# A change to a kernel

A Trainium2 kernel in Tile for eight cores. Each change is traced through the code before it is run; then its result is given, and at the end why.

## The inputs

From the reference program:

~~~python
kernel_name = 'mk_cond_resid_d4_seqx_r2_f6d737'
~~~

The reference program's inputs, by name, type and shape, before any split over the cores:

~~~text
x: bfloat16 [8, 512, 512]
cond_1024: bfloat16 [8, 512]
L0_cond_W_z: bfloat16 [512, 512]
L0_cond_U_z: bfloat16 [512, 512]
L0_cond_C_z: bfloat16 [512, 512]
L0_cond_b_z: bfloat16 [512]
L0_cond_W_r: bfloat16 [512, 512]
L0_cond_U_r: bfloat16 [512, 512]
L0_cond_C_r: bfloat16 [512, 512]
L0_cond_b_r: bfloat16 [512]
L0_cond_W: bfloat16 [512, 512]
L0_cond_U: bfloat16 [512, 512]
L0_cond_C: bfloat16 [512, 512]
L0_cond_b: bfloat16 [512]
L1_cond_conv_b: bfloat16 [512]
L1_cond_Wp: bfloat16 [512, 128]
L1_cond_bp: bfloat16 [128]
L1_cond_Ws: bfloat16 [512, 64]
L1_cond_bs: bfloat16 [64]
L1_cond_A_log: bfloat16 [64]
L1_cond_dt_log: bfloat16 [64]
L1_cond_Wo: bfloat16 [64, 512]
L1_cond_bo: bfloat16 [512]
L2_cond_W: bfloat16 [512, 1024]
L2_cond_b: bfloat16 [512]
L2_cond_alpha: bfloat16 [512]
L3_cond_base_up: bfloat16 [512, 512]
L3_cond_base_down: bfloat16 [512, 512]
L3_cond_ln_gamma: bfloat16 [512]
L3_cond_ln_beta: bfloat16 [512]
L3_cond_W1: bfloat16 [512, 512]
L3_cond_bias1: bfloat16 [512]
L3_cond_W2: bfloat16 [512, 16384]
L3_cond_bias2: bfloat16 [16384]
~~~

## The kernel

This version passes the check below. Lines that stand in the diff are not repeated here, as marked.

~~~python
import math
# ... lines 2 to 8 stand in the diff
F32 = mybir.dt.float32
AX = mybir.AxisListType
# ... lines 11 to 137 stand in the diff
        for w in range(NW):
            for lst, nm in ((A0, "A0"), (B0, "B0")):
                t = ct([128, 4, P], BF, f"{nm}_{w}")
                G.memset(t[:, :, 0:2], 0.0)
# ... lines 142 to 153 stand in the diff
                sl = slice(m * 128, (m + 1) * 128)
                for kc in range(4):
# ... lines 156 to 176 stand in the diff
            V.tensor_tensor_scan(fl(hv), fl(A0[w]), fl(B0[w]), 0.0, OP.mult, OP.add)
            hst[w] = hv
            yield
            dl = hv
# ... lines 181 to 275 stand in the diff
        lkc = ct([128, 4], F32, "lkc")
        leakB = ct([128, 4, W], BF, "leakB")
# ... lines 278 to 355 stand in the diff
        sq8 = ct([8, 512], F32, "sq8")
        cn = ct([8, 512], BF, "cn")
        cT = ct([128, 4, 8], BF, "cT")
        er = ct([128, 32], F32, "er")
        hT = ct([128, 4, 8], BF, "hT")
        hf = ct([128, 32], F32, "hf")
        wsb = ct([8, 8, 256], BF, "wsb")
        wt = ct([128, 4, 512], BF, "wt")
        De = ct([128, 4, 512], BF, "De")
        Ue = ct([128, 4, 512], BF, "Ue")
        def hyper():
            V.tensor_copy(cf[:], rows[0:8, :])
            V.tensor_reduce(st8[:, 0:1], cf[:], AX.X, OP.add)
            V.tensor_scalar(st8[:, 1:2], st8[:, 0:1], 1.0 / 512, None, OP.mult)
            V.tensor_scalar(cf[:], cf[:], st8[:, 1:2], None, OP.subtract)
            V.tensor_tensor(sq8[:], cf[:], cf[:], OP.mult)
            V.tensor_reduce(st8[:, 2:3], sq8[:], AX.X, OP.add)
            V.tensor_scalar(st8[:, 3:4], st8[:, 2:3], 1.0 / 512, 1e-5, OP.mult, OP.add)
# ... lines 374 to 385 stand in the diff
                    mm(ps[:, m * 8:m * 8 + 8], W1[:, kc, sl], cT[:, kc, :], start=(m == 0 and kc == 0))
                mm(ps[:, m * 8:m * 8 + 8], brow[:, 1, sl], ones[:, 0:8], stop=True)
# ... lines 388 to 450 stand in the diff
                for g in list(gens):
                    try:
                        next(g)
                    except StopIteration:
                        gens.remove(g)
# ... lines 456 to 513 stand in the diff
~~~

## The check

Each version is built for the chip and then run in the instruction-level simulator with its race detector on. The run must end, and the outputs must be finite and agree with the reference within bounds. A version can fail by a data race, a semaphore race, a deadlock, NaN or inf, wrong values, a read of memory that it has not written, or a refusal by the build. The simulator fills memory that was never written with NaN and refuses most reads of bytes that still belong to an earlier tile. Tile gives a tile its slot at its first write; tiles of one tag take their slots in the order in which the code first writes them, while other ready work may be reordered; a deadlock over slots is found when the kernel is built. The race detector takes semaphore waits and drains, with what follows from them, as order. Queue order serves between TensorE's matmuls and transposes, except in the row-tile case below; on another engine it does not order a compute instruction's write after an earlier compute instruction's read, whatever the distance. It also counts as data races, when nothing orders them, two engines on one PSUM bank and 32-partition quadrant, reads included; two matmuls from different row tiles of one tiling mode into one bank and quadrant; and two Pool instructions in which different Q7 cores both read or both write the same 16 partitions, the cores being counted from each operand's start partition. A wait on an engine's compute instruction covers its earlier compute instructions. Most reads of SBUF or PSUM bytes last written under another tensor's name are refused, padding included.

## Change 1, to the kernel above

~~~diff
--- before.py
+++ after.py
@@ -2,7 +2,7 @@
 from concourse import mybir
 import concourse.bass as bass
 from concourse.masks import make_identity
-from concourse.kernels.custom_comms.mesh import tile_mesh_allgather_device, tile_mesh_alltoall_device
+from concourse.kernels.custom_comms.mesh import tile_mesh_alltoall_device
 AF = mybir.ActivationFunctionType
 OP = mybir.AluOpType
 BF = mybir.dt.bfloat16
@@ -11,127 +11,128 @@
 CORES = ("core_a", "core_b", "hbm")
 GROUPS = [list(range(8))]
 D, T, W, NW, P = 512, 512, 128, 4, 130
-K0, K2, NJ = 3, 3, 4
-TOL = 2.0 ** -8
+K0, K2, NJ = 3, 3, 3
+TOL = 2.0 ** -7
 def input_shard_spec():
     return {
         "x": (CORES, None, None),
+        "L0_cond_C_r": (None, CORES),
+        "L0_cond_C_z": (None, CORES),
+        "L0_cond_C": (None, CORES),
         "L3_cond_W2": (None, CORES),
         "L3_cond_bias2": (CORES,),
     }
 def kernel(tc, ins, outs):
     nc = tc.nc
     out = outs[0]
-    V, S, G, PE = nc.vector, nc.scalar, nc.gpsimd, nc.tensor
+    V, S, G, PE, SP = nc.vector, nc.scalar, nc.gpsimd, nc.tensor, nc.sync
     I = {k: (v[:] if not isinstance(v, bass.AP) else v) for k, v in ins.items()}
     from contextlib import ExitStack
     with ExitStack() as st:
         cp = st.enter_context(tc.sbuf_pool(name="const", bufs=1))
-        sp = st.enter_context(tc.sbuf_pool(name="start", bufs=1))
-        ep = st.enter_context(tc.sbuf_pool(name="ev", bufs=1))
-        def half(slot, i, name):
-            t = pairs.setdefault(slot, None) or ep.tile([128, 8, 512], BF, name=slot)
-            pairs[slot] = t
-            v = t[:, 4 * i:4 * i + 4, :]
-            nc.sync.dma_start(out=v, in_=I[name].rearrange("(c p) e -> p c e", p=128))
-            return v
-        pairs = {}
-        wk = st.enter_context(tc.sbuf_pool(name="work", bufs=2))
-        pg = st.enter_context(tc.psum_pool(name="pg", bufs=5))
-        ph = st.enter_context(tc.psum_pool(name="ph", bufs=1))
+        ep = st.enter_context(tc.sbuf_pool(name="big", bufs=1))
+        hp_ = st.enter_context(tc.sbuf_pool(name="hst", bufs=2))
+        wk = st.enter_context(tc.sbuf_pool(name="work", bufs=1))
+        pg = st.enter_context(tc.psum_pool(name="pg", bufs=6))
         pm = st.enter_context(tc.psum_pool(name="pm", bufs=2))
         made = {}
         def ct(shape, dt, name):
             if name not in made:
                 made[name] = cp.tile(shape, dt, name=name)
             return made[name]
+        def psm():
+            return pm.tile([128, 512], F32, name="m")
+        def psg():
+            return pg.tile([128, 512], F32, name="g")
         def mm(o, l, r, start=False, stop=False):
             PE.matmul(o, l, r, start=start, stop=stop, skip_group_check=True)
         def fl(t):
             return t[:].rearrange("p c t -> p (c t)")
-        def load_w(name, eng, slot=None, cols=512):
-            t = sp.tile([128, 4, cols], BF, name=slot) if slot else ct([128, 4, cols], BF, "w_" + name)
-            src = I[name].rearrange("(c p) e -> p c e", p=128)
-            eng.dma_start(out=t[:], in_=src)
-            return t
-        SP = nc.sync
-        pid = SP.partition_id()
-        xn = sp.tile([128, 4, 512], BF, name="t0")
-        rows = ct([14, 512], BF, "rows")
-        G.memset(rows[:], 0.0)
+        def row(v):
+            return v.rearrange("(o e) -> o e", o=1)
+        def split(v):
+            return v.rearrange("(c p) e -> p c e", p=128)
+        big = {}
+        def half(slot, i, name):
+            if slot not in big:
+                big[slot] = ep.tile([128, 8, 512], BF, name=slot)
+            v = big[slot][:, 4 * i:4 * i + 4, :]
+            SP.dma_start(out=v, in_=split(I[name]))
+            return v
+        rows = ct([8, 512], BF, "rows")
+        xn = ct([128, 4, 512], BF, "xn")
+        Cs = ct([128, 3, 4, 2, 64], BF, "Cs")
+        SP.dma_start(out=rows[:], in_=I["cond_1024"])
+        SP.dma_start(out=xn[:], in_=split(I["x"][0]))
+        for g, nm in enumerate(("L0_cond_C_r", "L0_cond_C_z", "L0_cond_C")):
+            SP.dma_start(out=Cs[:, g, :, 0, :], in_=split(I[nm]))
+        Wr = half("e0", 0, "L0_cond_W_r")
+        Wz = half("e0", 1, "L0_cond_W_z")
+        Wh = half("e1", 0, "L0_cond_W")
+        Ur = half("e2", 0, "L0_cond_U_r")
+        Uz = half("e2", 1, "L0_cond_U_z")
+        Uh = half("e1", 1, "L0_cond_U")
         ident = ct([128, 128], BF, "ident")
         make_identity(nc, ident[:])
         vrow = ct([128, 3, 512], BF, "vrow")
         V.memset(vrow[:], 0.0)
+        rows2 = ct([6, 512], BF, "rows2")
+        G.memset(rows2[:], 0.0)
+        ones = ct([128, 128], BF, "ones")
+        V.memset(ones[:], 1.0)
         brow = ct([128, 2, 512], BF, "brow")
         V.memset(brow[:], 0.0)
-        def row(v):
-            return v.rearrange("(o e) -> o e", o=1)
-        SP.dma_start(out=xn[:], in_=I["x"][0].rearrange("(c p) e -> p c e", p=128))
-        SP.dma_start(out=rows[0:8, :], in_=I["cond_1024"])
-        SP.dma_start(out=rows[13:14, :], in_=I["cond_1024"][bass.ds(pid, 1), :])
-        for g, nm in enumerate(("L0_cond_b_r", "L0_cond_b_z", "L0_cond_b")):
-            SP.dma_start(out=vrow[64:65, g, :], in_=row(I[nm]))
-        for j, (nm, r, c0, n) in enumerate((("L2_cond_alpha", 8, 0, 512), ("L3_cond_ln_gamma", 9, 0, 512),
-                                            ("L3_cond_ln_beta", 10, 0, 512), ("L1_cond_conv_b", 11, 0, 512),
-                                            ("L1_cond_bp", 12, 0, 128), ("L1_cond_A_log", 12, 128, 64),
-                                            ("L1_cond_dt_log", 12, 256, 64), ("L1_cond_bs", 12, 384, 64))):
-            nc.gpsimd.dma_start(out=rows[r:r + 1, c0:c0 + n], in_=row(I[nm]))
-        Cr = load_w("L0_cond_C_r", SP, "t1")
-        Wr = half("e0", 0, "L0_cond_W_r")
-        Cz = load_w("L0_cond_C_z", SP, "t2")
-        Wz = half("e0", 1, "L0_cond_W_z")
-        Ch = load_w("L0_cond_C", SP, "t3")
-        Wh = half("e1", 0, "L0_cond_W")
-        Ur = half("e2", 0, "L0_cond_U_r")
-        Uz = half("e2", 1, "L0_cond_U_z")
-        Uh = half("e1", 1, "L0_cond_U")
-        Wp = load_w("L1_cond_Wp", SP, cols=128)
         Wsp = ct([128, 4, 128], BF, "Wsp")
         V.memset(Wsp[:], 0.0)
-        SP.dma_start(out=Wsp[:, :, 0:64], in_=I["L1_cond_Ws"].rearrange("(c p) e -> p c e", p=128))
-        Wo_n = ct([64, 512], BF, "Wo_n")
-        SP.dma_start(out=Wo_n[:], in_=I["L1_cond_Wo"])
         Wop = ct([128, 512], BF, "Wop")
         V.memset(Wop[:], 0.0)
-        SP.dma_start(out=Wop[64:65, :], in_=row(I["L1_cond_bo"]))
-        SP.dma_start(out=brow[0:1, 0, :], in_=row(I["L2_cond_b"]))
-        SP.dma_start(out=brow[0:1, 1, :], in_=row(I["L3_cond_bias1"]))
-        W2dh = []
-        for i in range(2):
-            t = sp.tile([128, 2, 1024], BF, name=f"t{4 + i}")
-            SP.dma_start(out=t[:], in_=I["L2_cond_W"][i * 256:(i + 1) * 256, :].rearrange("(c p) e -> p c e", p=128))
-            W2dh.append(t)
-        W1 = load_w("L3_cond_W1", SP, "t0")
-        b2row = ct([1, 2048], BF, "b2row")
-        SP.dma_start(out=b2row[:], in_=row(I["L3_cond_bias2"]))
-        W2s = [sp.tile([128, 2048], BF, name=f"t{3 + i}") for i in range(4)]
-        w2src = I["L3_cond_W2"].rearrange("(c p) e -> p c e", p=128)
-        for c in (3, 0, 1, 2):
-            SP.dma_start(out=W2s[c][:], in_=w2src[:, c, :])
-        Bdn = load_w("L3_cond_base_down", SP, "t1")
-        Bup = load_w("L3_cond_base_up", SP, "t2")
-        ones = ct([128, 128], BF, "ones")
-        V.memset(ones[:], 1.0)
-        cps = pm.tile([128, 512], F32, name="m")
+        for g, nm in enumerate(("L0_cond_b_r", "L0_cond_b_z", "L0_cond_b")):
+            G.dma_start(out=vrow[64:65, g, :], in_=row(I[nm]))
+        for nm, r, c0, n in (("L2_cond_alpha", 0, 0, 512), ("L3_cond_ln_gamma", 1, 0, 512),
+                             ("L3_cond_ln_beta", 2, 0, 512), ("L1_cond_conv_b", 3, 0, 512),
+                             ("L1_cond_bp", 4, 0, 128), ("L1_cond_A_log", 4, 128, 64),
+                             ("L1_cond_dt_log", 4, 256, 64), ("L1_cond_bs", 4, 384, 64)):
+            G.dma_start(out=rows2[r:r + 1, c0:c0 + n], in_=row(I[nm]))
+        G.dma_start(out=Wop[64:65, :], in_=row(I["L1_cond_bo"]))
+        G.dma_start(out=brow[0:1, 0, :], in_=row(I["L2_cond_b"]))
+        G.dma_start(out=brow[0:1, 1, :], in_=row(I["L3_cond_bias1"]))
+        vs = ct([128, 8, 4], BF, "vs")
+        V.memset(vs[:], 0.0)
+        vg = ct([128, 8, 4], BF, "vg")
+        colsC = ct([128, 4, 8], F32, "colsC")
+        condT = ct([128, 4, 8], BF, "condT")
+        cps = psm()
         for kc in range(4):
-            mm(cps[:, kc * 14:kc * 14 + 14], rows[:, kc * 128:(kc + 1) * 128], ident[0:14, 0:14], start=kc == 0, stop=kc == 3)
-        cols = ct([128, 4, 14], F32, "cols")
-        V.tensor_copy(fl(cols), cps[:, 0:56])
-        crow = ct([128, 4], BF, "crow")
-        V.tensor_copy(crow[:], cols[:, :, 13])
+            mm(cps[:, kc * 8:kc * 8 + 8], rows[:, kc * 128:(kc + 1) * 128], ident[0:8, 0:8], start=kc == 0, stop=kc == 3)
+        V.tensor_copy(fl(condT), cps[:, 0:32])
+        V.tensor_copy(fl(colsC), cps[:, 0:32])
+        for g in range(3):
+            V.tensor_copy(Cs[:, g, :, 1, :], Cs[:, g, :, 0, :])
+        vps = psm()
+        for g in range(3):
+            for kc in range(4):
+                mm(vps[:, g * 8:g * 8 + 8], Cs[:, g, kc, :, :].rearrange("p a e -> p (a e)"), condT[:, kc, :],
+                   start=(g == 0 and kc == 0), stop=kc == 3)
+        vpv = vps[:, 0:24].rearrange("p (g b) -> p b g", g=3)
+        V.tensor_copy(vs[:, :, 0:3], vpv)
+        V.tensor_tensor(vs[64:128, :, 0:3], vpv[64:128], vs[64:128, :, 0:3], OP.subtract)
+        tile_mesh_alltoall_device(tc, vg[:], vs[:], "R P S F -> S P R F".replace("R P S F", "R P S F"), replica_groups=GROUPS)
         xT = []
-        for w in range(NW):
-            ps = pm.tile([128, 512], F32, name="m")
+        def xtr(w):
+            ps = psm()
             for dcs in range(4):
                 mm(ps[:, dcs * 128:(dcs + 1) * 128], xn[:, w, dcs * 128:(dcs + 1) * 128], ident[:], start=dcs == 0, stop=dcs == 3)
             t = ct([128, 4, W], BF, f"xT{w}")
-            S.copy(t[:].rearrange("p c t -> p (c t)"), ps[:])
+            S.copy(fl(t), ps[:])
             xT.append(t)
-        for g, C in enumerate((Cr, Cz, Ch)):
-            ps = pm.tile([128, 512], F32, name="m")
-            for kc in range(4):
-                mm(ps[0:1, :], crow[:, kc:kc + 1], C[:, kc, :], start=kc == 0, stop=kc == 3)
+        xtr(0)
+        xtr(1)
+        id2 = ct([128, 64], BF, "id2")
+        V.tensor_tensor(id2[:], ident[:, 0:64], ident[:, 64:128], OP.add)
+        for g in range(3):
+            ps = psm()
+            for r in range(8):
+                mm(ps[0:1, r * 64:(r + 1) * 64], vg[:, r, g:g + 1], id2[:], start=r == 0, stop=r == 7)
             V.tensor_copy(vrow[0:1, g, :], ps[0:1, :])
             V.tensor_tensor(vrow[32:33, g, :], ps[0:1, :], vrow[0:1, g, :], OP.subtract)
         A0, B0 = [], []
@@ -142,12 +143,14 @@
                 lst.append(t)
         stats = ct([128, 4, NW], F32, "stats")
         def amax(i, w, src):
-            V.tensor_reduce(stats[:, i, w:w + 1], src, AX.XY, OP.max, apply_absolute_value=True)
+            V.tensor_reduce(stats[:, i, w:w + 1], src if i % 2 else src[:, 0:1, :], AX.XY, OP.max, apply_absolute_value=True)
         def xproj(ps, Wt, g, w):
             for m in range(4):
                 sl = slice(m * 128, (m + 1) * 128)
                 for kc in range(4):
                     mm(ps[:, sl], Wt[:, kc, sl], xT[w][:, kc, :], start=(m == 0 and kc == 0))
+            for m in range(4):
+                sl = slice(m * 128, (m + 1) * 128)
                 mm(ps[:, sl], vrow[:, g, sl], ones[:], stop=True)
         def prop(ps, Ut, rhs):
             for m in range(4):
@@ -156,21 +159,23 @@
                     mm(ps[:, sl], Ut[:, kc, sl], rhs(kc), stop=kc == 3)
         hst = {}
         s2 = lambda t: t[:, :, 2:P]
+        s1 = lambda t: t[:, :, 1:P - 1]
+        def wt_(nm, w, shape=(128, 4, W), dt=BF):
+            return wk.tile(list(shape), dt, name=f"{nm}{w % 2}")
         def L0(w):
-            pr = pg.tile([128, 512], F32, name="g")
-            pz = pg.tile([128, 512], F32, name="g")
+            pr, pz = psg(), psg()
             xproj(pr, Wr, 0, w)
             xproj(pz, Wz, 1, w)
-            px = pm.tile([128, 512], F32, name="m")
+            px = psm()
             xproj(px, Wh, 2, w)
-            z = wk.tile([128, 4, W], BF, name="z")
-            hh = wk.tile([128, 4, W], BF, name="hh")
+            z = wt_("z", w)
+            hh = wt_("hh", w)
             xh = ct([128, 512], BF, f"xh{w}")
             S.activation(fl(z), pz[:], AF.Sigmoid)
             S.activation(fl(hh), px[:], AF.Tanh)
             S.activation(s2(A0[w]), pz[:].rearrange("p (c t) -> p c t", c=4), AF.Sigmoid, scale=-1.0)
             S.copy(xh[:], px[:])
-            hv = wk.tile([128, 4, P], BF, name=f"h{w}")
+            hv = hp_.tile([128, 4, P], BF, name=f"h{w}")
             if w:
                 G.tensor_copy(B0[w][:, :, 1:2], hst[w - 1][:, :, P - 1:P])
             V.tensor_tensor(s2(B0[w]), z[:], hh[:], OP.mult)
@@ -181,95 +186,141 @@
             for k in range(K0):
                 hold = hst[w]
                 prop(pr, Ur, lambda kc: dl[:, kc, 1:P - 1])
-                r = wk.tile([128, 4, W], BF, name="r")
+                r = wt_("r", w)
                 S.activation(fl(r), pr[:], AF.Sigmoid)
                 prop(pz, Uz, lambda kc: dl[:, kc, 1:P - 1])
-                z = wk.tile([128, 4, W], BF, name="z")
+                rh = wt_("rh", w)
+                V.tensor_tensor(rh[:], r[:], s1(hold), OP.mult)
+                z = wt_("z", w)
                 S.activation(fl(z), pz[:], AF.Sigmoid)
                 S.activation(s2(A0[w]), pz[:].rearrange("p (c t) -> p c t", c=4), AF.Sigmoid, scale=-1.0)
-                rh = wk.tile([128, 4, W], BF, name="rh")
-                V.tensor_tensor(rh[:], r[:], hold[:, :, 1:P - 1], OP.mult)
-                ps = ph.tile([128, 512], F32, name="h")
+                ps = psm()
                 mm(ps[:], ident[:], xh[:], start=True)
                 prop(ps, Uh, lambda kc: rh[:, kc, :])
-                hh = wk.tile([128, 4, W], BF, name="hh")
+                hh = wt_("hh", w)
                 S.activation(fl(hh), ps[:], AF.Tanh)
                 if w:
                     G.tensor_copy(B0[w][:, :, 1:2], hst[w - 1][:, :, P - 1:P])
                 V.tensor_tensor(s2(B0[w]), z[:], hh[:], OP.mult)
-                hv = wk.tile([128, 4, P], BF, name=f"h{w}")
+                hv = hp_.tile([128, 4, P], BF, name=f"h{w}")
                 V.tensor_tensor_scan(fl(hv), fl(A0[w]), fl(B0[w]), 0.0, OP.mult, OP.add)
                 hst[w] = hv
                 if k < K0 - 1:
-                    dl = wk.tile([128, 4, P], BF, name=f"d{w}")
+                    dl = wk.tile([128, 4, P], BF, name=f"d{w % 2}")
                     V.tensor_tensor(dl[:, :, 1:P], hv[:, :, 1:P], hold[:, :, 1:P], OP.subtract)
                     if k == K0 - 2:
                         amax(0, w, s2(dl))
                 else:
-                    dq = wk.tile([128, 4, W], BF, name="dq")
+                    dq = wt_("dq", w)
                     G.tensor_tensor(dq[:], s2(hv), s2(hold), OP.subtract)
                     amax(1, w, dq[:])
                 yield
+        Wp = ct([128, 4, 128], BF, "Wp")
+        SP.dma_start(out=Wp[:], in_=split(I["L1_cond_Wp"]))
+        SP.dma_start(out=Wsp[:, :, 0:64], in_=split(I["L1_cond_Ws"]))
+        Wo_n = ct([64, 512], BF, "Wo_n")
+        SP.dma_start(out=Wo_n[:], in_=I["L1_cond_Wo"])
+        pid = SP.partition_id()
+        ownrow = ct([1, 512], BF, "ownrow")
+        SP.dma_start(out=ownrow[:], in_=I["cond_1024"][bass.ds(pid, 1), :])
+        W2dh = []
+        f0 = ep.tile([128, 8, 512], BF, name="f0")[:].rearrange("p a b -> p (a b)").rearrange("p (c e) -> p c e", c=4)
+        for i in range(2):
+            SP.dma_start(out=f0[:, 2 * i:2 * i + 2, :], in_=split(I["L2_cond_W"][i * 256:(i + 1) * 256, :]))
+        f1 = ep.tile([128, 8, 512], BF, name="f1")
+        W1 = f1[:, 0:4, :]
+        SP.dma_start(out=W1, in_=split(I["L3_cond_W1"]))
+        b2row = ct([1, 2048], BF, "b2row")
+        SP.dma_start(out=b2row[:], in_=row(I["L3_cond_bias2"]))
+        w2src = split(I["L3_cond_W2"])
+        W2s = []
+        for c in range(4):
+            if c % 2 == 0:
+                f2 = ep.tile([128, 8 * 516], BF, name=f"f{2 + c // 2}")
+            W2s.append(f2[:, 2048 * (c % 2):2048 * (c % 2) + 2048])
+            SP.dma_start(out=W2s[c], in_=w2src[:, c, :])
+        Bdn = f1[:, 4:8, :]
+        SP.dma_start(out=Bdn, in_=split(I["L3_cond_base_down"]))
+        Bup = ct([128, 4, 512], BF, "Bup")
+        SP.dma_start(out=Bup[:], in_=split(I["L3_cond_base_up"]))
         sm = ct([64, 4], F32, "sm")
+        cols = ct([128, 4, 6], F32, "cols")
+        crow = ct([128, 4, 1], BF, "crow")
         convb = ct([128, 4], BF, "convb")
         dec = ct([64, 1], F32, "dec")
-        decB = ct([64, W], F32, "decB")
+        decB = ct([64, 2 * W], F32, "decB")
         Wpk = ct([128, 8, 4, 128], BF, "Wpk")
         biasP = ct([128, 1], F32, "biasP")
-        yb = [ct([128, W], BF, f"yb{i}") for i in range(2)]
+        tiny = ct([64, 4], F32, "tiny")
+        yb = [ct([128, 2 * W], BF, f"yb{i}") for i in range(2)]
         def prepL1():
-            S.activation(sm[:, 0:2], cols[0:64, 1:3, 12], AF.Softplus)
-            V.tensor_copy(sm[:, 2:3], cols[0:64, 3, 12:13])
-            V.tensor_copy(convb[:], cols[:, :, 11])
+            cps = psm()
+            for kc in range(4):
+                mm(cps[:, kc * 8:kc * 8 + 6], rows2[:, kc * 128:(kc + 1) * 128], ident[0:6, 0:6], start=kc == 0, stop=True)
+                mm(cps[:, kc * 8 + 6:kc * 8 + 7], ownrow[:, kc * 128:(kc + 1) * 128], ident[0:1, 0:1], stop=True)
+            cv = cps[:, 0:32].rearrange("p (c n) -> p c n", c=4)
+            V.tensor_copy(cols[:], cv[:, :, 0:6])
+            V.tensor_copy(crow[:], cv[:, :, 6:7])
+            V.tensor_copy(convb[:], cols[:, :, 3])
+            S.activation(sm[:, 0:2], cols[0:64, 1:3, 4], AF.Softplus)
+            S.activation(tiny[0:1, 0:1], sm[0:1, 0:1], AF.Sigmoid)
+            V.tensor_copy(sm[:, 2:3], cols[0:64, 3, 4:5])
             V.tensor_tensor(dec[:], sm[:, 0:1], sm[:, 1:2], OP.mult)
             V.tensor_scalar(dec[:], dec[:], -1.0, 1.0, OP.mult, OP.add)
-            V.tensor_scalar(decB[:], ones[0:64, :], dec[:, 0:1], None, OP.mult)
+            V.tensor_scalar(decB[:, 0:W], ones[0:64, :], dec[:, 0:1], None, OP.mult)
+            V.tensor_copy(decB[:, W:2 * W], decB[:, 0:W])
             V.tensor_scalar(Wop[0:64, :], Wo_n[:], sm[:, 1:2], None, OP.mult)
+            yield
             for kc in range(4):
                 for k in range(8):
-                    V.tensor_scalar(Wpk[:, k, kc, :], Wp[:, kc, :], cols[:, kc, k:k + 1], None, OP.mult)
-            bps = pm.tile([128, 512], F32, name="m")
+                    V.tensor_scalar(Wpk[:, k, kc, :], Wp[:, kc, :], colsC[:, kc, k:k + 1], None, OP.mult)
+            bps = psm()
             for kc in range(4):
                 mm(bps[:, 0:1], Wp[:, kc, :], convb[:, kc:kc + 1], start=kc == 0, stop=kc == 3)
-            V.tensor_tensor(biasP[:], bps[:, 0:1], cols[:, 0, 12:13], OP.add)
+            V.tensor_tensor(biasP[:], bps[:, 0:1], cols[:, 0, 4:5], OP.add)
             for t in yb:
                 G.memset(t[:], 0.0)
                 G.memset(t[64:65, :], 1.0)
             yield
-        x1s, Ss, x2s = {}, {}, {}
-        def L1(w):
-            x1 = ct([128, 4, 8 + W], BF, f"x1_{w}")
-            if w:
-                G.tensor_copy(x1[:, :, 0:8], x1s[w - 1][:, :, W:W + 8])
+        x1p, Ss, x2s = {}, {}, {}
+        def L1(p):
+            N = 2 * W
+            x1 = ct([128, 4, 8 + N], BF, f"x1_{p}")
+            if p:
+                G.tensor_copy(x1[:, :, 0:8], x1p[p - 1][:, :, N:N + 8])
             else:
                 G.memset(x1[:, :, 0:8], 0.0)
-            V.tensor_tensor(x1[:, :, 8:8 + W], xT[w][:], s2(hst[w]), OP.add)
-            x1s[w] = x1
-            ps = pm.tile([128, 512], F32, name="m")
+            for i in range(2):
+                V.tensor_tensor(x1[:, :, 8 + i * W:8 + (i + 1) * W], xT[2 * p + i][:], s2(hst[2 * p + i]), OP.add)
+            x1p[p] = x1
+            ps = psm()
             for k in range(8):
                 for kc in range(4):
-                    mm(ps[:, 0:W], Wpk[:, k, kc, :], x1[:, kc, 1 + k:1 + k + W], start=(k == 0 and kc == 0), stop=(k == 7 and kc == 3))
+                    mm(ps[:, 0:N], Wpk[:, k, kc, :], x1[:, kc, 1 + k:1 + k + N], start=(k == 0 and kc == 0), stop=(k == 7 and kc == 3))
             for kc in range(4):
-                mm(ps[:, W:2 * W], Wsp[:, kc, :], x1[:, kc, 8:8 + W], stop=kc == 3)
-            Ct = wk.tile([64, W], F32, name="Ct")
-            S.activation(Ct[:], ps[64:128, 0:W], AF.Tanh, bias=biasP[64:128, 0:1])
-            Bt = wk.tile([64, W], F32, name="Bt")
-            S.activation(Bt[:], ps[0:64, 0:W], AF.Softplus, bias=biasP[0:64, 0:1])
-            bu = wk.tile([64, W], F32, name="bu")
-            V.scalar_tensor_tensor(bu[:], ps[0:64, W:2 * W], sm[:, 2:3], Bt[:], OP.add, OP.mult)
-            sc = ct([64, W], F32, f"sc{w}")
-            V.tensor_tensor_scan(sc[:], decB[:], bu[:], Ss[w - 1][:, W - 1:W] if w else 0.0, OP.mult, OP.add)
-            Ss[w] = sc
-            y = yb[w % 2]
+                mm(ps[:, N:2 * N], Wsp[:, kc, :], x1[:, kc, 8:8 + N], stop=kc == 3)
+            Bt = wk.tile([64, N], F32, name="Bt")
+            S.activation(Bt[:], ps[0:64, 0:N], AF.Softplus, bias=biasP[0:64, 0:1])
+            S.activation(tiny[0:1, 0:1], Bt[0:1, 0:1], AF.Sigmoid)
+            Ct = wk.tile([64, N], F32, name="Ct")
+            S.activation(Ct[:], ps[64:128, 0:N], AF.Tanh, bias=biasP[64:128, 0:1])
+            bu = wk.tile([64, N], F32, name="bu")
+            V.scalar_tensor_tensor(bu[:], ps[0:64, N:2 * N], sm[:, 2:3], Bt[:], OP.add, OP.mult)
+            sc = ct([64, N], F32, f"sc{p}")
+            V.tensor_tensor_scan(sc[:], decB[:], bu[:], Ss[p - 1][:, N - 1:N] if p else 0.0, OP.mult, OP.add)
+            Ss[p] = sc
+            y = yb[p % 2]
             V.tensor_tensor(y[0:64, :], Ct[:], sc[:], OP.mult)
-            po = pm.tile([128, 512], F32, name="m")
-            for m in range(4):
-                sl = slice(m * 128, (m + 1) * 128)
-                mm(po[:, sl], ident[:], x1[:, m, 8:8 + W], start=m == 0)
-                mm(po[:, sl], Wop[:, sl], y[:], stop=True)
-            x2 = ct([128, 4, W], BF, f"x2_{w}")
-            S.copy(fl(x2), po[:])
-            x2s[w] = x2
+            yield
+            for i in range(2):
+                po = psm()
+                for m in range(4):
+                    sl = slice(m * 128, (m + 1) * 128)
+                    mm(po[:, sl], ident[:], x1[:, m, 8 + i * W:8 + (i + 1) * W], start=m == 0)
+                    mm(po[:, sl], Wop[:, sl], y[:, i * W:(i + 1) * W], stop=True)
+                x2 = ct([128, 4, W], BF, f"x2_{2 * p + i}")
+                S.copy(fl(x2), po[:])
+                x2s[2 * p + i] = x2
             yield
         WzT = ct([128, 4, 512], BF, "WzT")
         WhT = ct([128, 4, 512], BF, "WhT")
@@ -278,78 +329,78 @@
         def prepL2():
             for dst, off in ((WhT, 0), (WzT, 512)):
                 for ec in range(4):
-                    ps = pm.tile([128, 512], F32, name="m")
+                    ps = psm()
                     for dc in range(4):
-                        mm(ps[:, dc * 128:(dc + 1) * 128], W2dh[dc // 2][:, dc % 2, off + ec * 128:off + (ec + 1) * 128], ident[:], start=dc == 0, stop=True)
+                        mm(ps[:, dc * 128:(dc + 1) * 128], f0[:, dc, off + ec * 128:off + (ec + 1) * 128], ident[:], start=dc == 0, stop=True)
                     S.copy(dst[:, ec, :], ps[:])
-                yield
-            V.tensor_scalar(lkc[:], cols[:, :, 8], -1.0, 1.0, OP.mult, OP.add)
+                    yield
+            V.tensor_scalar(lkc[:], cols[:, :, 0], -1.0, 1.0, OP.mult, OP.add)
             for c in range(4):
                 V.tensor_scalar(leakB[:, c, :], ones[:], lkc[:, c:c + 1], None, OP.mult)
             yield
         h2 = {}
-        dcur = {}
         def gate_x(pt, x2):
             for m in range(4):
                 sl = slice(m * 128, (m + 1) * 128)
                 for kc in range(4):
                     mm(pt[:, sl], WzT[:, kc, sl], x2[:, kc, :], start=(m == 0 and kc == 0))
                 mm(pt[:, sl], brow[:, 0, sl], ones[:], stop=True)
-        def L2(w):
+        def L2(w, E):
             x2 = x2s[w]
-            pt = pg.tile([128, 512], F32, name="g")
+            pt = psg()
             gate_x(pt, x2)
-            g = wk.tile([128, 4, W], BF, name="g2")
+            g = wt_("g2", w)
             S.activation(fl(g), pt[:], AF.Sigmoid)
-            u = wk.tile([128, 4, W], BF, name="u2")
+            u = wt_("u2", w)
             V.tensor_tensor(u[:], g[:], x2[:], OP.mult)
-            def setinit(hb):
-                if w:
-                    G.tensor_copy(hb[:, :, 1:2], h2[w - 1][:, :, P - 1:P])
-                else:
-                    G.tensor_copy(hb[:, :, 1:2], crow[:].rearrange("p (c o) -> p c o", o=1))
-            hb = wk.tile([128, 4, P], BF, name=f"h{w}")
+            hb = ct([128, 4, P], BF, f"hb{w}")
+            def setinit():
+                G.tensor_copy(hb[:, :, 1:2], h2[w - 1][:, :, P - 1:P] if w else crow[:])
+            setinit()
             S.activation(s2(hb), u[:], AF.Tanh)
-            setinit(hb)
+            h2[w] = hb
             for j in range(NJ):
-                lh = wk.tile([128, 4, W], BF, name="lh")
-                G.tensor_tensor(lh[:], leakB[:], hb[:, :, 1:P - 1], OP.mult)
-                s = wk.tile([128, 4, W], BF, name="s_")
+                lh = wt_("lh", w)
+                E.tensor_tensor(lh[:], leakB[:], s1(hb), OP.mult)
+                s = wt_("s_", w)
                 V.tensor_tensor(s[:], lh[:], u[:], OP.add)
-                hb = wk.tile([128, 4, P], BF, name=f"h{w}")
                 S.activation(s2(hb), s[:], AF.Tanh)
-                setinit(hb)
-            h2[w] = hb
+                yield
+            if w % 2:
+                setinit()
+            lh = wt_("lh", w)
+            G.tensor_tensor(lh[:], leakB[:], s1(hb), OP.mult)
             yield
             dl = hb
             for k in range(K2):
-                lh = wk.tile([128, 4, W], BF, name="lh")
-                G.tensor_tensor(lh[:], leakB[:], hb[:, :, 1:P - 1], OP.mult)
                 prop(pt, WhT, lambda kc: dl[:, kc, 1:P - 1])
-                g = wk.tile([128, 4, W], BF, name="g2")
+                g = wt_("g2", w)
                 S.activation(fl(g), pt[:], AF.Sigmoid)
-                u = wk.tile([128, 4, W], BF, name="u2")
+                u = wt_("u2", w)
                 V.tensor_tensor(u[:], g[:], x2[:], OP.mult)
-                s = wk.tile([128, 4, W], BF, name="s_")
+                s = wt_("s_", w)
                 V.tensor_tensor(s[:], lh[:], u[:], OP.add)
-                y = wk.tile([128, 4, W], BF, name="y_")
+                y = wt_("y_", w)
                 S.activation(fl(y), fl(s), AF.Tanh)
-                q = wk.tile([128, 4, W], BF, name="q_")
+                q = wt_("q_", w)
                 S.activation(fl(q), fl(y), AF.Square)
                 V.tensor_tensor(s2(B0[w]), y[:], s2(hb), OP.subtract)
-                q1 = wk.tile([128, 4, W], BF, name="q1_")
+                q1 = wt_("q1_", w)
                 V.tensor_scalar(q1[:], q[:], -1.0, 1.0, OP.mult, OP.add)
                 V.tensor_tensor(s2(A0[w]), q1[:], leakB[:], OP.mult)
+                if w:
+                    G.tensor_tensor(B0[w][:, :, 1:2], h2[w - 1][:, :, P - 1:P], hb[:, :, 1:2], OP.subtract)
+                else:
+                    G.memset(B0[w][:, :, 1:2], 0.0)
+                dl = wk.tile([128, 4, P], BF, name=f"dd{w % 2}")
+                V.tensor_tensor_scan(fl(dl), fl(A0[w]), fl(B0[w]), 0.0, OP.mult, OP.add)
                 if k >= K2 - 2:
                     amax(2 + k - (K2 - 2), w, s2(B0[w]))
-                if w:
-                    G.tensor_tensor(B0[w][:, :, 1:2], h2[w - 1][:, :, P - 1:P], hb[:, :, 1:2], OP.subtract)
-                dl = wk.tile([128, 4, P], BF, name=f"d{w}")
-                V.tensor_tensor_scan(fl(dl), fl(A0[w]), fl(B0[w]), 0.0, OP.mult, OP.add)
-                hn = wk.tile([128, 4, P], BF, name=f"h{w}")
-                V.tensor_tensor(hn[:, :, 1:P], hb[:, :, 1:P], dl[:, :, 1:P], OP.add)
-                hb = hn
-                h2[w] = hb
+                last = k == K2 - 1
+                (V if last else G).tensor_tensor(hb[:, :, 1:P], hb[:, :, 1:P], dl[:, :, 1:P], OP.add)
+                if not last:
+                    lh = wt_("lh", w)
+                    G.tensor_tensor(lh[:], leakB[:], s1(hb), OP.mult)
                 yield
         cf = ct([8, 512], F32, "cf")
         st8 = ct([8, 8], F32, "st8")
@@ -374,12 +425,13 @@
             G.memset(st8[:, 5:6], -0.5)
             G.tensor_tensor(st8[:, 4:5], st8[:, 3:4], st8[:, 5:6], OP.pow)
             V.tensor_scalar(cn[:], cf[:], st8[:, 4:5], None, OP.mult)
-            ps = pm.tile([128, 512], F32, name="m")
+            ps = psm()
             for kc in range(4):
                 mm(ps[:, kc * 8:kc * 8 + 8], cn[:, kc * 128:(kc + 1) * 128], ident[0:8, 0:8], start=kc == 0, stop=True)
             for kc in range(4):
-                V.tensor_scalar(cT[:, kc, :], ps[:, kc * 8:kc * 8 + 8], cols[:, kc, 9:10], cols[:, kc, 10:11], OP.mult, OP.add)
-            ps = pm.tile([128, 512], F32, name="m")
+                V.tensor_scalar(cT[:, kc, :], ps[:, kc * 8:kc * 8 + 8], cols[:, kc, 1:2], cols[:, kc, 2:3], OP.mult, OP.add)
+            yield
+            ps = psm()
             for m in range(4):
                 sl = slice(m * 128, (m + 1) * 128)
                 for kc in range(4):
@@ -388,63 +440,76 @@
             S.activation(er[:], ps[:, 0:32], AF.Erf, scale=1 / math.sqrt(2))
             V.scalar_tensor_tensor(hf[:], er[:], 1.0, ps[:, 0:32], OP.add, OP.mult)
             V.tensor_scalar(fl(hT), hf[:], 0.5, None, OP.mult)
+            yield
             for q in range(4):
-                ps = pm.tile([128, 512], F32, name="m")
-                for kc in range(4):
-                    rhs = W2s[kc][:].rearrange("p (d r) -> p r d", r=8)[:, 2 * q:2 * q + 2, :]
+                ps = psm()
+                for kc in range(4):
+                    rhs = W2s[kc].rearrange("p (d r) -> p r d", r=8)[:, 2 * q:2 * q + 2, :]
                     mm(ps[0:8, :].rearrange("p (r d) -> p r d", r=2), hT[:, kc, :], rhs, start=kc == 0)
                 rhs = b2row[:].rearrange("p (d r) -> p r d", r=8)[:, 2 * q:2 * q + 2, :]
                 mm(ps[0:8, :].rearrange("p (r d) -> p r d", r=2), ones[0:1, 0:8], rhs, stop=True)
                 S.copy(wsb[:, 2 * q:2 * q + 2, :], ps[0:8, :].rearrange("p (r d) -> p r d", r=2))
-            yield
+                yield
             wd_in = nc.dram_tensor("wd_in", [8, 8, 256], BF)
             wd_out = nc.dram_tensor("wd_out", [8, 8, 256], BF)
-            nc.sync.dma_start(out=wd_in[:], in_=wsb[:])
+            SP.dma_start(out=wd_in[:], in_=wsb[:])
             tile_mesh_alltoall_device(tc, wd_out[:].rearrange("s r d -> (s r d)"), wd_in[:].rearrange("s r d -> (s r d)"),
                                       "R (S c) -> S (R c)", replica_groups=GROUPS)
             G.memset(wt[:], 0.0)
             for q in range(4):
-                nc.sync.dma_start(out=wt[0:8, q, :].rearrange("r (s d) -> r s d", s=2),
-                                  in_=wd_out[2 * q:2 * q + 2, :, :].rearrange("s r d -> r s d"))
+                SP.dma_start(out=wt[0:8, q, :].rearrange("r (s d) -> r s d", s=2),
+                             in_=wd_out[2 * q:2 * q + 2, :, :].rearrange("s r d -> r s d"))
             yield
             for m in range(4):
                 sl = slice(m * 128, (m + 1) * 128)
-                ps = pm.tile([128, 512], F32, name="m")
+                ps = psm()
                 mm(ps[:], ident[:], Bdn[:, m, :], start=True)
                 mm(ps[:], wt[:, 2, sl], wt[:, 3, :], stop=True)
                 S.copy(De[:, m, :], ps[:])
-                ps = pm.tile([128, 512], F32, name="m")
+                ps = psm()
                 mm(ps[:], wt[:, 1, sl], wt[:, 0, :], start=True)
                 for kc in range(4):
                     mm(ps[:, kc * 128:(kc + 1) * 128], Bup[:, kc, sl], ident[:], stop=True)
                 S.mul(Ue[:, m, :], ps[:], 0.5)
                 yield
-        def L3(w):
-            x3 = wk.tile([128, 4, W], BF, name="x3")
-            V.tensor_tensor(x3[:], x2s[w][:], s2(h2[w]), OP.add)
-            ps = pm.tile([128, 512], F32, name="m")
+        evs = {}
+        def ev_tiles(ws):
+            for w in ws:
+                if w < 2:
+                    evs[w] = ep.tile([128, 8, 512], BF, name=f"f{w}")[:]
+                else:
+                    n = 516 if w == NW - 1 else 512
+                    evs[w] = ep.tile([128, 8 * 516], BF, name=f"f{w}")[:, 0:8 * n].rearrange("p (r f) -> p r f", r=8)
+            return [evs[w] for w in ws]
+        def L3(w, E, cc, sem):
+            x3 = wt_("x3", w)
+            E.tensor_tensor(x3[:], x2s[w][:], s2(h2[w]), OP.add)
+            ps = psg()
             for m in range(4):
                 sl = slice(m * 128, (m + 1) * 128)
                 for kc in range(4):
                     mm(ps[:, sl], De[:, kc, sl], x3[:, kc, :], start=(m == 0 and kc == 0), stop=kc == 3)
-            e = wk.tile([128, 512], BF, name="e3")
+            e = wt_("e3", w, (128, 512))
             S.activation(e[:], ps[:], AF.Erf, scale=1 / math.sqrt(2))
-            mid = wk.tile([128, 4, W], BF, name="mid")
+            mid = wt_("mid", w)
             V.scalar_tensor_tensor(fl(mid), e[:], 1.0, ps[:], OP.add, OP.mult)
-            po = pm.tile([128, 512], F32, name="m")
+            po = psg()
             for l in range(4):
                 mm(po[:], mid[:, l, :], Ue[:, l, :], start=l == 0)
             for m in range(4):
                 mm(po[:, m * 128:(m + 1) * 128], x3[:, m, :], ident[:], stop=True)
             n = 516 if w == NW - 1 else 512
-            ob = wk.tile([128, n], BF, name=f"ob{n}")
+            ob = wt_(f"ob{n}", w, (128, n))
             S.copy(ob[:, 0:512], po[:])
             if w == NW - 1:
                 V.tensor_reduce(ob[:, 512:516], stats[:], AX.X, OP.max)
-            inc = cc.remote_dma_broadcast_einops(evs[w][:], ob[:], remote_sem=cc.sems[w], repeat="R p f -> S p R f")
-            cc.wait_inc(cc.sems[w], inc, acquire=[evs[w][:]])
-            nc.sync.dma_start(out=out[:, w * W:(w + 1) * W, :].rearrange("r t f -> t r f"), in_=evs[w][:, :, 0:512])
-            yield
+            inc = cc.remote_dma_broadcast_einops(evs[w], ob[:], remote_sem=sem, repeat="R p f -> S p R f")
+            cc.wait_inc(sem, inc, acquire=[evs[w]])
+            SP.dma_start(out=out[:, w * W:(w + 1) * W, :].rearrange("r t f -> t r f"), in_=evs[w][:, :, 0:512])
+        def gather(ws, E):
+            with tc.collective(replica_groups=GROUPS, shared_outs=ev_tiles(ws), sems=len(ws)) as cc:
+                for i, w in enumerate(ws):
+                    L3(w, E, cc, cc.sems[i])
         def run(*gens):
             gens = list(gens)
             while gens:
@@ -456,58 +521,115 @@
         def chain(*fs):
             for f in fs:
                 yield from f()
+        def both(*fs):
+            gens = [f() for f in fs]
+            while gens:
+                for g in list(gens):
+                    try:
+                        next(g)
+                    except StopIteration:
+                        gens.remove(g)
+                yield
         def steps(g, n=1):
             for _ in range(n):
                 next(g, None)
+        p1, p2, hy = prepL1(), prepL2(), hyper()
         a, b = L0(0), L0(1)
-        p1, p2, hy = prepL1(), prepL2(), hyper()
         steps(a)
         steps(b)
+        xtr(2)
+        xtr(3)
         for k in range(K0):
             steps(a)
             steps(b)
             steps(p1)
             steps(p2, 3)
-        steps(p2, 9)
+        steps(a)
+        steps(b)
+        run(p1, p2)
         c, d = L0(2), L0(3)
-        e = chain(lambda: L1(0), lambda: L1(1), lambda: L2(0))
+        e = chain(lambda: L1(0), lambda: both(lambda: L2(0, G), lambda: L2(1, V)))
         steps(c)
         steps(e, 2)
         steps(d)
+        steps(hy, 2)
         for k in range(K0):
             steps(c)
+            steps(e)
             steps(d)
-            steps(e, 2)
-            steps(hy)
-        run(chain(lambda: L1(2), lambda: L1(3)))
+            steps(e)
+            steps(hy, 2)
+        run(c, d)
+        run(L1(1))
+        run(hy)
+        f = both(lambda: L2(2, V), lambda: L2(3, V))
+        steps(f, 2)
         run(e)
-        gs = [L2(1), L2(2), L2(3)]
-        for k in range(K2 + 1):
-            for g in gs:
-                steps(g)
-            steps(hy, 2)
-        run(hy)
-        def ev_tiles():
-            return [ep.tile([128, 8, 516 if w == NW - 1 else 512], BF, name=f"e{w}") for w in range(NW)]
-        evs = ev_tiles()
-        with tc.collective(replica_groups=GROUPS, shared_outs=[t[:] for t in evs], sems=NW) as cc:
-            for w in range(NW):
-                run(L3(w))
-        gm = cp.tile([128, 4], BF, name="gm")
+        steps(f, 2)
+        gather((0, 1), G)
+        run(f)
+        gather((2, 3), V)
+        gm = ct([128, 4], BF, "gm")
         V.tensor_reduce(gm[:], evs[NW - 1][:, :, 512:516].rearrange("p r c -> p c r"), AX.X, OP.max)
-        ps = pm.tile([128, 512], F32, name="m")
+        ps = psm()
         for i in range(4):
             mm(ps[0:1, i * 128:(i + 1) * 128], gm[:, i:i + 1], ident[:], start=i == 0, stop=True)
-        mx = cp.tile([1, 2, 2], F32, name="mx")
+        mx = ct([1, 2, 2], F32, "mx")
         V.tensor_reduce(mx[:].rearrange("p a b -> p (a b)"), ps[0:1, :].rearrange("p (c t) -> p c t", c=4), AX.X, OP.max)
-        ck = cp.tile([1, 4, 2], F32, name="ck")
+        ck = ct([1, 4, 2], F32, "ck")
         V.tensor_tensor(ck[:, 0, :], mx[:, :, 0], mx[:, :, 1], OP.subtract)
-        V.tensor_scalar(ck[:, 0, 0:1], ck[:, 0, 0:1], 0.003, None, OP.mult); V.tensor_scalar(ck[:, 0, 1:2], ck[:, 0, 1:2], 1, None, OP.mult)
+        V.tensor_scalar(ck[:, 0, :], ck[:, 0, :], TOL, None, OP.mult)
         V.tensor_tensor(ck[:, 1, :], mx[:, :, 1], mx[:, :, 1], OP.mult)
         V.tensor_tensor(ck[:, 2, :], ck[:, 1, :], ck[:, 0, :], OP.is_le)
-        bad = cp.tile([1, 1], mybir.dt.int32, name="bad")
+        bad = ct([1, 1], mybir.dt.int32, "bad")
         V.tensor_reduce(ck[:, 3, 0:1], ck[:, 2, :], AX.X, OP.add)
         V.tensor_scalar(bad[:], ck[:, 3, 0:1], -1.0, 2.0, OP.mult, OP.add)
         flag = nc.values_load(bad[0:1, 0:1], min_val=0, max_val=2)
         with tc.If(flag > 0):
-            SP.dma_start(out=out[0, 0:128, :], in_=De[:, 0, :])
+            big.clear()
+            fWr, fWz = half("e0", 0, "L0_cond_W_r"), half("e0", 1, "L0_cond_W_z")
+            fWh, fUh = half("e1", 0, "L0_cond_W"), half("e1", 1, "L0_cond_U")
+            fUr, fUz = half("e2", 0, "L0_cond_U_r"), half("e2", 1, "L0_cond_U_z")
+            for w in range(NW):
+                hs = hp_.tile([128, 4, P], BF, name=f"h{w}")
+                G.memset(hs[:], 0.0)
+                if w:
+                    G.tensor_copy(hs[:, :, 1:2], hst[w - 1][:, :, P - 1:P])
+                hst[w] = hs
+                with tc.For_i(0, W, 1):
+                    pr, pz = psg(), psg()
+                    xproj(pr, fWr, 0, w)
+                    prop(pr, fUr, lambda kc: hs[:, kc, 1:P - 1])
+                    xproj(pz, fWz, 1, w)
+                    prop(pz, fUz, lambda kc: hs[:, kc, 1:P - 1])
+                    r, z, z1, rh, hh = (wt_(nm, w) for nm in ("r", "z", "dq", "rh", "hh"))
+                    S.activation(fl(r), pr[:], AF.Sigmoid)
+                    S.activation(fl(z), pz[:], AF.Sigmoid)
+                    S.activation(fl(z1), pz[:], AF.Sigmoid, scale=-1.0)
+                    V.tensor_tensor(rh[:], r[:], s1(hs), OP.mult)
+                    ps = psm()
+                    xproj(ps, fWh, 2, w)
+                    prop(ps, fUh, lambda kc: rh[:, kc, :])
+                    S.activation(fl(hh), ps[:], AF.Tanh)
+                    V.tensor_tensor(hh[:], z[:], hh[:], OP.mult)
+                    V.tensor_tensor(z1[:], z1[:], s1(hs), OP.mult)
+                    V.tensor_tensor(s2(hs), z1[:], hh[:], OP.add)
+            run(L1(0))
+            run(L1(1))
+            for w in range(NW):
+                hs = ct([128, 4, P], BF, f"hb{w}")
+                G.memset(hs[:], 0.0)
+                G.tensor_copy(hs[:, :, 1:2], h2[w - 1][:, :, P - 1:P] if w else crow[:])
+                h2[w] = hs
+                with tc.For_i(0, W, 1):
+                    pt = psg()
+                    gate_x(pt, x2s[w])
+                    prop(pt, WhT, lambda kc: hs[:, kc, 1:P - 1])
+                    g, lh = wt_("g2", w), wt_("lh", w)
+                    S.activation(fl(g), pt[:], AF.Sigmoid)
+                    V.tensor_tensor(lh[:], leakB[:], s1(hs), OP.mult)
+                    V.tensor_tensor(g[:], g[:], x2s[w][:], OP.mult)
+                    V.tensor_tensor(lh[:], lh[:], g[:], OP.add)
+                    S.activation(s2(hs), lh[:], AF.Tanh)
+            gather((0, 1), V)
+            gather((2, 3), V)
~~~

### Trace

1. Hunks in order.
- Header: the allgather import goes, `NJ` 4→3, `TOL` 2^-7, three C matrices sharded by column.
- Pools: "work" `bufs=2`→1, "hst" `bufs=2`, "big" with tags e0–e2 and f0–f3; PSUM `pg` 6, `pm` 2, eight banks.
- Loads: `rows` has 8 rows, `rows2` 6, `Cs` is duplicated; `vs`/`vg` pass an all-to-all; `id2` sums the halves.
- `amax` samples chunk 0 for even i; `wt_` tags work tiles by `w % 2`.
- L0: `h` moves to `hp_`, order of `rh`. L1 works on pairs of windows with two yields.
- L2: `hb` is a const tile updated in place, `lh` is carried over yields. `hyper` has more yields.
- L3 and `gather`: two collectives. Driver: new interleaving of generators, and an exact fallback in the `If`.

2. Space, in bytes per partition, padded to 32.
- const, large tiles: 16,896 up to `Wop`, then xT 4,096, A0/B0 8,448, xh 4,096, Wp/Wo_n/ownrow 3,072, b2row 4,096, Bup 4,096, decB 1,024, Wpk 8,192, yb 1,024, x1 4,224, sc 2,048, x2 4,096, WzT/WhT 8,192, leakB 1,024, hb 4,224, cf/sq8/cn 5,120, wsb 4,096, wt 4,096, De/Ue 8,192 = 100,352; small tiles 1,376; sum 101,728.
- big: 3·8,192 + 2·8,192 + 2·8,256 = 57,472. hst: 8·1,056 = 8,448.
- work: 8,192 + 2,112 + 2,048 + 3,072 + 14,336 + 2,112 + 6,144 + 3,104 = 41,120.
The total is 208,768. The Trainium skill's SBUF page gives about 208 KiB usable, so about 4,000 bytes remain for anything a helper takes unseen.

3. Is the all-to-all path right? `vps[:, g*8:g*8+8]` gets 64 columns of C twice against `condT`; only the first matmul has `start`, so later column groups overwrite on clear bits, as the PSUM page states. `vs[64:128]` becomes the residual (one PSUM input, one SBUF input). `vs` pads are zeroed by `V.memset(vs[:], 0.0)`. Receiver: `vg[:, r, g:g+1]` against `id2` adds high and residual into columns r·64. The shapes [128,8,4] match "R P S F -> S P R F". The helper's body is not printed.

4. Is every byte of `cps` in `prepL1` written before its read? Columns kc·8+0..5 come from `rows2`, column 6 from `ownrow`; column 7 is not written, but the reads are `cv[:, :, 0:6]` and `cv[:, :, 6:7]`. Closed.

5. Column 0 of `hb` is never written outside the fallback. Its readers are `s1` (columns 1..128), `s2` (2..129), `hb[:, :, 1:2]`, `hb[:, :, 1:P]`, `h2[w - 1][:, :, P - 1:P]` and `dl[:, kc, 1:P - 1]`. None touches column 0.

6. `hst` slots: L0 makes four `h{w}` tiles; `hold` and `hv` are the two alive at once, and `bufs=2` covers them. PSUM tag g: a and b hold four, c takes two, d reuses a's two, and the two `pt` of e reuse b's; nothing held is asked for again too early.

7. Now the work tags, one slot each. Which tiles stay alive over a yield? In L2, `u` is written once before the j loop and read by `V.tensor_tensor(s[:], lh[:], u[:], OP.add)` in j = 0, 1, 2, with a `yield` after each j. `lh` is written before the yield that precedes k = 0, and again under `if not last:` at the end of k = 0 and 1; it is read in the next step. Windows 0 and 2 share "u20" and "lh0"; windows 1 and 3 share "u21" and "lh1". Does any step of f come between such a write and its read in e?

8. Count the steps of e. `steps(e, 2)` reaches L1(0)'s two yields (after `y`, after the `x2s` loop). In the loop over K0 = 3, `steps(e)` stands twice, six steps. Step 1 leaves L1(0) and runs `both` on L2(0) and L2(1) to the yield in j = 0; step 2 is j = 1; step 3 is j = 2; step 4 writes the carried `lh`; step 5 is k = 0; step 6 is k = 1. At k = 1 `last = k == K2 - 1` is false, so step 6 ends by writing `lh`, call it lhA, in tag "lh0" for window 0. Its reader is in k = 2, not yet traced.

9. `run(c, d)`, `run(L1(1))` and `run(hy)` do not advance e. Then `f = both(lambda: L2(2, V), lambda: L2(3, V))` and `steps(f, 2)` trace j = 0 and j = 1 of windows 2 and 3. L2(2) writes "g20", then `u` = uC in "u20", and in j = 0 a new `lh` = lhC in "lh0". Only after that does `run(e)` trace k = 2 of L2(0): `g`, then `u` = uA2 in "u20", then `V.tensor_tensor(s[:], lh[:], u[:], OP.add)` reading lhA and uA2.

10. Dependencies with one slot:
- lhC needs lhA released, so it needs the k = 2 read of lhA.
- That read also needs uA2 written.
- uA2 comes after uC in tag "u20", so it needs uC released, which needs all three j reads of uC; the third is traced by the `steps(f, 2)` after `run(e)`.
- The first of those reads, in j = 0, needs lhC.
lhC → lhA's read → uA2 → uC's release → lhC's reader → lhC: a closed cycle.

11. Can reordering break it? Tiles of one tag are first written in the code's order, so uA2 cannot overtake uC, nor can lhA's successor take another slot: "work" has `bufs=1`. Both `u` writes and both `s` writes are on VectorE, but the cycle does not need that queue. Windows 1 and 3 form the same cycle on "u21" and "lh1". With the earlier `bufs=2` the pool would have had a second slot; the new line removes it. The first a/b phase and c/d with e use disjoint tags or tiles that finish within a step, apart from L0's `dl`: "d0" carries over yields, but a is finished before c starts.

12. Remaining places. `gather((0, 1), G)` reuses f0 and f1, last read by `prepL2` and `hyper`, both run out by then; x3, e3, mid and ob tags do not occur in f. The fallback takes fresh tiles of e0–e2 and a free `h{w}` slot. The branch flag comes from gathered statistics, equal on all cores.

13. Weighing. The cycle of step 10 follows from the printed step counts and holds on every schedule, and the scheduler meets it while allocating slots, before any simulation. Ranked behind it: the unseen handling of SBUF operands in the all-to-all helper, and the about 4,000 spare bytes. Forecast: the build stops with a deadlock over the work slots.

Verdict before the run: it deadlocks (chance of passing: 6 in 100).

### Result

The version deadlocked.

~~~text
concourse.bass_interp.DeadlockException: Deadlock detected!
Tile lh0_2062 (needed by I-2063, InstTensorTensor from kernel.py::364) is waiting for a slot of tag 'lh0' (without tag= or offset=, a tile's tag is its name) of pool 'work' (bufs=1); all of that tag's slots are held by lh0_1866.
Tile u20_2128 (needed by I-2129, InstTensorTensor from kernel.py::380) is waiting for a slot of tag 'u20' (without tag= or offset=, a tile's tag is its name) of pool 'work' (bufs=1); all of that tag's slots are held by u20_2057.
Tile u21_2163 (needed by I-2164, InstTensorTensor from kernel.py::380) is waiting for a slot of tag 'u21' (without tag= or offset=, a tile's tag is its name) of pool 'work' (bufs=1); all of that tag's slots are held by u21_2090.
If the tiles on a line above must be live at the same time, raise bufs= for their tag or give some of them another tag.
Core 0, ins I-2065, InstTensorTensor from kernel.py::366 deadlocked waiting for instruction I-2063, InstTensorTensor from kernel.py::364 to complete in instruction I-2065
Core 0, ins I-2066, InstActivation from kernel.py::367 deadlocked waiting for instruction I-2063, InstTensorTensor from kernel.py::364 to complete in instruction I-2066
Core 0, ins I-2066, InstActivation from kernel.py::367 deadlocked waiting for instruction I-2065, InstTensorTensor from kernel.py::366 to complete in instruction I-2066
Core 0, ins I-2093, InstTensorCopy from kernel.py::358 deadlocked waiting for instruction I-2066, InstActivation from kernel.py::367 to complete in instruction I-2093
Core 0, ins I-2096, InstTensorTensor from kernel.py::364 deadlocked waiting for instruction I-2093, InstTensorCopy from kernel.py::358 to complete in instruction I-2096
Core 0, ins I-2098, InstTensorTensor from kernel.py::366 deadlocked waiting for instruction I-2096, InstTensorTensor from kernel.py::364 to complete in instruction I-2098
[cut]
~~~

## Trying a fix

Step 10 found this cycle: lh0_2062 is its lhC behind lhA (lh0_1866), u20_2128 its uA2 behind uC (u20_2057), and u21_2163 the window 1/3 twin from step 11. A repair must give windows 2 and 3 their own slots for both carried tiles, without the 4,096 bytes that new tags would take.

~~~diff
--- before.py
+++ after.py
@@ -162,4 +162,6 @@
         s1 = lambda t: t[:, :, 1:P - 1]
         def wt_(nm, w, shape=(128, 4, W), dt=BF):
+            if w > 1:
+                nm = {"u2": "rh", "lh": "r"}.get(nm, nm)
             return wk.tile(list(shape), dt, name=f"{nm}{w % 2}")
         def L0(w):
~~~

Windows 2 and 3 take u and lh from the equally large r and rh slots, idle after run(c, d). Then lhC and uA2 no longer wait on lhA and uC; the other shared work tiles end within a step. The space total stays 208,768. The fallback reuses r and rh only after f ends. The open risk is a fault the deadlock hid, in the all-to-all helper, the collectives or the values. Chance of passing: 66 in 100.

The patched version passed the check.

The run confirms that no deadlock over slots remains and that the values agree; the patched version was not run on a chip. The patch cures the fault and keeps the overlap. `u` and `lh` of windows 2 and 3 now wait for L0's last `rh` and `r` of the same window, an order that the data already gives: `u` reads `x2`, which comes from L0's last `hv`. "A repair must give" new slots is too strong: by the same trace, `run(e)` before f would also remove this cycle. "End within a step" is false for `dl` in dd0 and dd1, which f asks for only after `run(e)`.

## Why change 1 failed

The deciding rule comes from the check's stated terms: a tile takes its slot at its first write, and tiles of one tag are first written in the code's order. With `bufs=1`, a tile whose last read is traced after the next tile of its tag makes that next tile wait for it.

Before the change, L2 wrote `u` and `lh` and traced all their reads with no `yield` between, and "work" had two slots.

On a chip. The build stops while the instructions are being ordered, so no program exists and nothing reaches a chip.

The trace in hindsight. Step 10 decided it, resting on the step counts of 8 and 9, and both hold. The sums of step 2 recount to 101,728 and 208,768, and the patched version keeps that total. Of the counterpart claimed in step 11 for windows 1 and 3, the printed messages name the wait on `u21` but none on `lh1`: the `lh` write of window 3, I-2096, is reported as waiting for I-2093. The `lh1` half rests on the code. It left open the all-to-all helper of steps 3 and 13 and the spare bytes; the passing run settles both for the check. No second fault showed.

To carry over. When interleaved generators share single-slot tags, list each tile that stays live over a `yield`, then count the driver's steps to see whether another generator on the same tag writes before its last read is traced. Waits in opposite directions on two tags close a cycle when the release that each waits for needs the write that the other holds back, and the second tag need not hold a tile over a `yield`. Here `lh` alone would close one with `s_`: lhC waits for the k = 2 `s` that reads lhA, that `s` comes after window 2's j = 0 `s` in tag "s_0", and the j = 0 `s` reads lhC.
